# A change to a kernel

A Trainium2 kernel in raw Bass. Each change is traced through the code before it is run; then its result is given, and at the end why.

## The kernel

This version passes the check below. Parts that the changes do not touch are left out, as marked.

~~~python
import concourse.bass as bass
from concourse import mybir
from contextlib import ExitStack
F32, F16, I32 = mybir.dt.float32, mybir.dt.float16, mybir.dt.int32
ALU = mybir.AluOpType
ACT = mybir.ActivationFunctionType
AX = mybir.AxisListType.X
P = 128
C = 64
HEADS, HD = 4, 16
GROUP = 4
GE = GROUP * P
LO = 256
# ... lines 14 to 21 left out
class Pool2:
# ... lines 23 to 29 left out
    def sem(self, name):
        self.counters.append(self.nc.alloc_semaphore(f"{self.tag}_{name}"))
        return self.counters[-1]
    def sems(self, name, n=2):
        return [self.sem(f"{name}{k}") for k in range(n)]
    def passed(self, engine):
        if engine not in self.marks:
            self.marks[engine] = self.sem(f"passed_{engine}")
# ... lines 38 to 43 left out
class Steps:
    def __init__(self, eng, sem, base=0):
        self.eng, self.sem, self.base, self.n = eng, sem, base, 0
    def did(self, ins):
        ins.then_inc(self.sem, 1)
        self.n += 1
    def settle(self):
        self.eng.wait_ge(self.sem, self.base + self.n)
    def link(self, ins):
        self.did(ins)
        self.settle()
def need(eng, sem, value):
    if not (isinstance(value, int) and value == 0):
        eng.wait_ge(sem, value)
def repeat(eng, n, body):
    body(0)
    if n > 1:
        with eng.Fori(1, n) as i:
            body(i)
def setup(nc, k, d, io):
    T, HP, S = d["T"], d["HP"], d["S"]
# ... lines 65 to 87 left out
    after = t.sb("after", [P, 1])
# ... lines 89 to 91 left out
    loaded, wl, made, v_step, shifted, keyed, counted, summed = (
        t.sem(n) for n in ("loaded", "weights", "made", "v_step", "shifted", "keyed", "counted", "summed"))
    n_weights = 1 + 4 + 4 + 6 + 1 + 8 + 1 + 2 * GROUP
    with nc.Block() as block:
        @block.sync
        def _(sp):
# ... lines 98 to 100 left out
            sp.wait_ge(made, 1)
# ... lines 102 to 122 left out
        def _(g):
            nc.gpsimd.memset(k.w_kvx[:, :, :], 0.0)
            nc.gpsimd.memset(k.w_fc[:, :, :], 0.0)
            nc.gpsimd.memset(k.w_out[:, :, :], 0.0).then_inc(made, 1)
            nc.gpsimd.memset(k.ident[:, :], 0.0)
            nc.gpsimd.memset(k.ones[:, :], 1.0)
            nc.gpsimd.memset(tri[:, :], 1.0).then_inc(made, 1)
# ... lines 130 to 137 left out
            nc.gpsimd.memset(k.earlier[:, :], 1.0).then_inc(made, 1)
            g.wait_ge(made, 3)
            nc.gpsimd.affine_select(out=k.ident[:, :], in_=k.ident[:, :], compare_op=ALU.not_equal, fill=1.0,
                                    base=0, pattern=[[-1, P]], channel_multiplier=1)
            nc.gpsimd.affine_select(out=k.below[:, :], in_=tri[:, :], compare_op=ALU.is_gt, fill=0.0,
                                    base=0, pattern=[[1, P]], channel_multiplier=-1)
            last = k.earlier[:, GE - P:GE]
            nc.gpsimd.affine_select(out=last, in_=last, compare_op=ALU.is_gt, fill=0.0,
                                    base=0, pattern=[[-1, P]], channel_multiplier=1).then_inc(made, 1)
        @block.tensor
        def _(pe):
            pe.wait_ge(counted, 1)
            pe.wait_ge(made, 3)
            nc.tensor.matmul(ps[0:1, 0:4], k.ones[:, 0:1], drops[:, :], start=True, stop=True).then_inc(summed, 1)
        @block.vector
        def _(v):
            st = Steps(v, v_step)
# ... lines 155 to 161 left out
            st.did(nc.vector.tensor_tensor(drop[:, 1:T], key[:, 0:T - 1], key[:, 1:T], ALU.is_gt))
# ... lines 163 to 174 left out
class Digits:
    def __init__(self, nc, m, d, key):
        self.hi, self.lo = m.sb(f"hi_{key}", [P, d["T"]]), m.sb(f"lo_{key}", [P, d["T"]])
# ... lines 178 to 181 left out
def digits(nc, k, m, d, io, key):
    T, S = d["T"], d["S"]
# ... lines 184 to 191 left out
    loaded, step, stored = t.sem("loaded"), t.sem("step"), t.sem("stored")
    with nc.Block() as block:
        @block.sync
        def _(sp):
            sp.dma_start(ki[:, :], io[f"{key}_pt"]).then_inc(loaded, 16)
            sp.dma_start(ti[:, :], io[f"{key}_tp"]).then_inc(loaded, 16)
            sp.wait_ge(step, 2)
            sp.dma_start(g.hi_rows, hi16[:, :]).then_inc(stored, 16)
            sp.dma_start(g.key_rows, kf[:, :]).then_inc(stored, 16)
            sp.wait_ge(stored, 32)
        @block.vector
        def _(v):
            st = Steps(v, step)
# ... lines 205 to 210 left out
            nc.vector.tensor_copy(g.hi[:, :], dig[:, 0, :])
            nc.vector.tensor_copy(g.lo[:, :], dig[:, 1, :])
    t.close()
def one_hots(nc, k, g, at, lo_out, hi_out):
    nc.vector.tensor_scalar(lo_out, k.iota_lo[:, :], g.lo[:, bass.ds(at, 1)], None, ALU.is_equal)
    return nc.vector.tensor_scalar(hi_out, k.iota_hi[:, :, :], g.hi[:, bass.ds(at, 1)], None, ALU.is_equal)
class Counting:
    H = 14
    def __init__(self, nc, k, t, d, key):
# ... lines 220 to 223 left out
        self.hot, self.used = t.sem("count_hot"), t.sem("count_used")
    def vector(self, v, i, lo, hi):
        for j in range(lo, hi):
            if not isinstance(i, int) or i > 0:
# ... lines 228 to 230 left out
    def tensor(self, pe, i, lo, hi):
        for j in range(lo, hi):
            pe.wait_ge(self.hot, i * self.H + j + 1)
            for q in range(BLK):
                ins = self.nc.tensor.matmul(self.table[:, q * LO:(q + 1) * LO], self.hi1[:, j, q, :],
                                            self.lo1[:, j, :], start=False, stop=False, skip_group_check=True)
            ins.then_inc(self.used, 1)
def first_places(nc, k, t, d, key, counts, store_last):
    HP = d["HP"]
# ... lines 240 to 245 left out
    totals, based, step, last_ready, out_s = (t.sem(n) for n in ("totals", "based", "step", "last_ready", "out"))
    with nc.Block() as block:
        @block.vector
        def _(v):
            st = Steps(v, step)
# ... lines 251 to 254 left out
            st.did(nc.vector.tensor_tensor(start[:, :], run[:, :], count[:, :], ALU.subtract))
# ... lines 256 to 278 left out
class Messages:
    def __init__(self, nc, k, t, d, io):
# ... lines 281 to 293 left out
        self.s = {n: t.sems(n) for n in ("idx_in", "gathered", "x_used", "xT", "xT_sb", "tp", "out_ps", "out_used",
                                         "step", "pay_ready", "stored", "x_stored")}
        self.e = {n: t.sem(n) for n in ("ea_in", "h1_ps", "h1_sb", "h2_ps", "h2_sb", "w_ps", "w_sb", "kv_ps")}
        self.init = t.sem("init")
# ... lines 298 to 301 left out
    def attributes(self, sp, i):
        need(sp, self.e["h1_ps"], i)
        sp.sem_inc(self.t.passed("sp"), 1)
        sp.dma_start(self.ea[:, :], self.io["ea"][bass.ds(i, 1), :, :].rearrange("a p e -> p (a e)"))\
            .then_inc(self.e["ea_in"], 16)
    def sync(self, sp, i, next):
        for b in range(2):
            at = i * 2 * GROUP + b * GROUP
            need(sp, self.s["gathered"][b], i * 2 * GROUP * 16)
            sp.sem_inc(self.t.passed("sp"), 1)
            for side, key in enumerate(("src", "dst") if b == 0 else ("dst", "src")):
                sp.dma_start(self.idx[b][:, side, :], self.io[f"{key}_pt"][:, bass.ds(at, GROUP)])\
                    .then_inc(self.s["idx_in"][b], 16)
        if next:
            self.attributes(sp, i + 1)
    def gpsimd(self, g, i):
        for b in range(2):
            g.wait_ge(self.s["idx_in"][b], i * 32 + 32)
            need(g, self.s["x_used"][b], i)
            need(g, self.s["xT"][b], i)
# ... lines 322 to 328 left out
    def fc1(self, pe, i):
        pe.wait_ge(self.e["ea_in"], i * 16 + 16)
        need(pe, self.e["w_sb"], i)
# ... lines 332 to 341 left out
    def turn(self, pe, b, i):
        pe.wait_ge(self.s["gathered"][b], i * 128 + 128)
        if b == 0:
            need(pe, self.s["tp"][1], i)
        for q in range(GROUP):
            ins = self.nc.tensor.transpose(self.ps_x[b][:, q * P:(q + 1) * P], self.xg[b][:, q, :],
                                           self.k.ident[:, :])
        ins.then_inc(self.s["xT"][b], 1)
    def kv(self, pe, i):
        for b in range(2):
            pe.wait_ge(self.s["xT_sb"][b], i + 1)
            ins = self.nc.tensor.matmul(self.ps_x[0][:, :], self.k.w_kvx[:, b, :], self.xt[b][:, :], start=(b == 0),
                                        stop=(b == 1))
        ins.then_inc(self.e["kv_ps"], 1)
    def outputs(self, pe, b, i):
        pe.wait_ge(self.s["tp"][b], i + 1)
        if b == 0:
            need(pe, self.s["out_used"][1], i)
        else:
            pe.wait_ge(self.s["out_used"][0], i + 1)
        for q in range(GROUP):
            ins = self.nc.tensor.matmul(self.out_tile(q, 0, 3 * C), self.xt[b][:, q * P:(q + 1) * P],
                                        self.k.w_out[:, b, :], start=True, stop=True)
        ins.then_inc(self.s["out_ps"][b], 1)
    def tensor(self, pe, i, next, fill):
        self.turn(pe, 0, i)
        fill(0)
        self.turn(pe, 1, i)
        if next:
            self.fc1(pe, i + 1)
        self.kv(pe, i)
        fill(1)
        if next:
            self.fc2(pe, i + 1)
        self.outputs(pe, 0, i)
        if next:
            self.fc3(pe, i + 1)
        fill(2)
        self.outputs(pe, 1, i)
    def out_tile(self, q, lo, hi):
        return self.ps_o[:, q // 2, (q % 2) * 3 * C + lo:(q % 2) * 3 * C + hi]
    def store(self, act, i):
        for b in range(2):
            at = i * 2 * GROUP + b * GROUP
            act.wait_ge(self.s["pay_ready"][b], i + 1)
            act.sem_inc(self.t.passed("act"), 1)
            act.dma_start(self.k.d_pay_rows[:, bass.ds(at, GROUP), 0:XD], self.pay[b][:, :, C:])\
                .then_inc(self.s["stored"][b], 16)
    def store_x(self, act, b, i):
        act.wait_ge(self.s["x_used"][b], i + 1)
        act.sem_inc(self.t.passed("act"), 1)
        act.dma_start(self.k.d_pay_rows[:, bass.ds(i * 2 * GROUP + b * GROUP, GROUP), XD:], self.xd[b][:, :, :])\
            .then_inc(self.s["x_stored"][b], 16)
    def silu(self, act, n, out, i):
        act.wait_ge(self.e[f"h{n}_ps"], i + 1)
        self.nc.scalar.activation(out[:, :], self.ps_e[:, :], ACT.Silu, bias=self.k.b_col[:, n - 1:n])\
            .then_inc(self.e[f"h{n}_sb"], 1)
    def filters(self, act, i):
        act.wait_ge(self.e["w_ps"], i + 1)
# ... lines 401 to 418 stand in the diff
            self.attributes(sp, 0)
        if pe:
            self.fc1(pe, 0)
            self.fc2(pe, 0)
            self.fc3(pe, 0)
        if act:
            self.silu(act, 1, self.h1, 0)
            self.silu(act, 2, self.h2, 0)
            self.filters(act, 0)
    def take(self, v, b, i):
        v.wait_ge(self.s["gathered"][b], i * 128 + 128)
        need(v, self.s["x_stored"][b], i * 16)
# ... lines 431 to 439 left out
    def payload(self, v, b, i):
        nc, k, s = self.nc, self.k, self.s
        st = Steps(v, s["step"][b], i)
        pay, qb = self.pay[b], self.qb[b]
        need(v, s["stored"][b], i * 16)
# ... lines 445 to 458 left out
                                qb[:, :, :].rearrange("p g (h c) -> p g h c", h=HEADS), AX, ALU.add)\
            .then_inc(s["pay_ready"][b], 1)
class FirstNodes:
    def __init__(self, nc, k, t, d, io, J):
        self.nc, self.k, self.t, self.J, self.R = nc, k, t, J, d["R"]
        self.x = t.sb("nodes_x", [P, J, C])
        self.cen = t.sb("nodes_cen", [P, J, C])
        self.sq = t.sb("nodes_sq", [P, J, C])
        self.res = t.sb("nodes_res", [P, J, XW])
        self.stat = t.sb("nodes_stat", [P, 4, J])
        self.eps = t.sb("nodes_eps", [P, 1])
        self.last = t.sb("nodes_last", [P, d["R"]])
        self.rows_in = io["x"].rearrange("(p r) c -> p r c", r=d["R"])
        self.rows_out = k.d_xt.rearrange("(a b) o -> a (b o)", b=XW)[0:d["N_PAD"], :]\
            .rearrange("(p r) c -> p r c", r=d["R"])
        (self.last_in, self.x_in, self.step, self.centred, self.squared, self.dev, self.made,
         self.stored) = (t.sem(f"nodes_{n}") for n in ("last_in", "x_in", "step", "centred", "squared", "dev",
                                                       "made", "stored"))
    def sync(self, sp, n, at, rows):
# ... lines 478 to 502 stand in the diff
        nc, st = self.nc, Steps(v, self.step, n * 4 + 3)
        v.wait_ge(self.dev, n + 1)
        need(v, self.stored, n * 16)
        st.did(nc.vector.reciprocal(self.stat[:, 3, 0:rows], self.stat[:, 2, 0:rows]))
        nc.vector.tensor_scalar(self.res[:, 0:rows, C], self.last[:, bass.ds(at, rows)], 1.0, None, ALU.mult)
        st.settle()
        nc.vector.tensor_tensor(self.res[:, 0:rows, 0:C], self.cen[:, 0:rows, :],
                                self.stat[:, 3, 0:rows].unsqueeze(2).to_broadcast([P, rows, C]), ALU.mult)\
            .then_inc(self.made, 1)
    def store(self, act, n, at, rows):
        act.wait_ge(self.made, n + 1)
        act.sem_inc(self.t.passed("act"), 1)
        act.dma_start(self.rows_out[:, bass.ds(at, rows), :], self.res[:, 0:rows, :]).then_inc(self.stored, 16)
def edges_and_nodes(nc, k, d, io):
    T, R = d["T"], d["R"]
    t = Pool2(nc, "msg")
# ... lines 519 to 526 stand in the diff
    ZR = R // A
    zeros = c.sb("zeros", [P, max(ZR, R - A * ZR), C])
    acc_rows = k.d_acc[0:d["N_PAD"], :].rearrange("(p r) c -> p r c", r=R)
    with nc.Block() as block:
        @block.sync
        def _(sp):
            m.begin(sp=sp)
            sp.wait_ge(zeroed, 2)
            def body(i):
                m.sync(sp, i, True)
                sp.dma_start(acc_rows[:, bass.ds(i * ZR, ZR), :], zeros[:, 0:ZR, :]).then_inc(zero_s, 16)
            repeat(sp, A, body)
            if R > A * ZR:
                sp.dma_start(acc_rows[:, A * ZR:R, :], zeros[:, 0:R - A * ZR, :]).then_inc(zero_s, 16)
            for rows in (k.d_acc[d["N_PAD"]:d["SPARE"], :], *(z[d["E_PAD"]:d["E_PAD"] + P, :] for z in k.d_z)):
                sp.dma_start(rows, zeros[:, 0, :]).then_inc(zero_s, 16)
            sp.wait_ge(zero_s, 16 * (A + (R > A * ZR) + 1 + len(k.d_z)))
        @block.gpsimd
        def _(g):
            repeat(g, A, lambda i: m.gpsimd(g, i))
        @block.tensor
        def _(pe):
# ... lines 549 to 551 left out
            repeat(pe, A, lambda i: m.tensor(pe, i, True, lambda n: counting.tensor(pe, i, cuts[n], cuts[n + 1])))
        @block.scalar
        def _(act):
            m.begin(act=act)
            repeat(act, A, lambda i: m.scalar(act, i, True))
        @block.vector
        def _(v):
# ... lines 559 to 563 left out
            def body(i):
                for b in range(2):
                    m.take(v, b, i)
                    counting.vector(v, i, b * Counting.H // 2, (b + 1) * Counting.H // 2)
                m.multiply(v, i)
                for b in range(2):
                    m.payload(v, b, i)
            repeat(v, A, body)
    first_places(nc, k, c, d, "src", counting.table, True)
    c.close()
    f = Pool2(nc, "nodes")
    nodes = FirstNodes(nc, k, f, d, io, J)
    init = f.sem("init")
    with nc.Block() as block:
        @block.sync
# ... lines 579 to 591 stand in the diff
                m.gpsimd(g, i)
        @block.tensor
        def _(pe):
            with pe.Fori(A, m.N - 1) as i:
                m.tensor(pe, i, True, lambda n: None)
            m.tensor(pe, m.N - 1, False, lambda n: None)
# ... lines 598 to 616 stand in the diff
        @block.vector
# ... lines 618 to 637 stand in the diff
    def __init__(self, nc, k, t, d, key, payload, width, dt, out):
        two = range(2)
        HP = d["HP"]
        self.nc, self.k, self.t, self.g, self.key = nc, k, t, k.digits[key], k.key[key]
        self.N, self.HP, self.payload, self.out = d["S"] // 2, HP, payload, out
        self.hi_b = [t.sb(f"hi_b{b}", [HP, GE], F16) for b in two]
        self.key_b = [t.sb(f"key_b{b}", [P, GE]) for b in two]
        self.pay = [t.sb(f"pay{b}", [P, GROUP, width], dt) for b in two]
        self.hi_t = [t.sb(f"hi_t{b}", [HP, BLK, GE], F16) for b in two]
        self.lo1 = [t.sb(f"lo1{b}", [P, GROUP, LO], F16) for b in two]
        self.hi1 = [t.sb(f"hi1{b}", [P, GROUP, BLK, HP], F16) for b in two]
        self.next = t.sb("next", [HP, KEYS_PER_PART], I32)
        self.low = [t.sb(f"low{b}", [HP, KEYS_PER_PART], F16) for b in two]
# ... lines 651 to 661 left out
        self.zeroed, self.started, self.whole = t.sem("zeroed"), t.sem("started"), t.sem("next_made")
    def sync(self, sp, i):
        s, g = self.s, self.g
        for b in range(2):
            at = i * 2 + b
            need(sp, s["prepared"][b], i)
            sp.sem_inc(self.t.passed("sp"), 1)
            sp.dma_start(self.hi_b[b][:, :], g.hi_rows[bass.ds(at, 1), :].to_broadcast([self.HP, GE]))\
                .then_inc(s["rows_in"][b], 16)
            sp.dma_start(self.key_b[b][:, :], g.key_rows[bass.ds(at, 1), :].to_broadcast([P, GE]))\
                .then_inc(s["rows_in"][b], 16)
            need(sp, s["scattered"][b], i * GROUP * 16)
            sp.sem_inc(self.t.passed("sp"), 1)
            sp.dma_start(self.pay[b][:, :, :], self.payload[:, bass.ds(i * 2 * GROUP + b * GROUP, GROUP), :])\
                .then_inc(s["pay_in"][b], 16)
    def scalar(self, act, b, n):
        s, nc = self.s, self.nc
        if b == 0:
            need(act, s["updated"][1], n)
            act.wait_ge(self.started, 1)
        else:
            act.wait_ge(s["updated"][0], n + 1)
        need(act, s["looked"][b], n)
        need(act, s["split"][1 - b], n + b)
        nc.scalar.activation(self.next[:, :], self.table[:, :], ACT.Copy).then_inc(self.whole, 1)
        act.wait_ge(self.whole, n * 2 + (b + 1))
        by = self.next[:, :].bitcast(mybir.dt.uint8).rearrange("p (c b) -> p c b", b=4)
        nc.scalar.activation(self.low[b][:, :], by[:, :, 0], ACT.Copy)
        nc.scalar.activation(self.high[b][:, :], by[:, :, 1], ACT.Copy, scale=256.0).then_inc(s["split"][b], 1)
    def begin(self, pe):
        pe.wait_ge(self.zeroed, 1)
        for half in (self.g.start_hi, self.g.start_lo):
            for q in range(0, KEYS_PER_PART, 512):
                ins = self.nc.tensor.matmul(self.table[:, q:q + 512], self.ident16[0:self.HP, 0:self.HP],
                                            half[:, q:q + 512], start=False, stop=False, skip_group_check=True)
        ins.then_inc(self.started, 1)
    def update(self, pe, b, n):
# ... lines 699 to 701 left out
        for g in range(GROUP):
            for q in range(BLK):
                ins = nc.tensor.matmul(self.table[:, q * LO:(q + 1) * LO], self.hi1[b][:, g, q, :],
                                       self.lo1[b][:, g, :], start=False, stop=False, skip_group_check=True)
        ins.then_inc(s["updated"][b], 1)
    def lookup(self, pe, b, n):
        s, nc = self.s, self.nc
        need(pe, s["reduced"][b], n)
        for g in range(GROUP):
            m = 0
            for part in (self.low[b], self.high[b]):
                for q in range(BLK):
                    ins = nc.tensor.matmul(self.look[b][:, g, :], self.hi_t[b][:, q, g * P:(g + 1) * P],
                                           part[:, q * LO:(q + 1) * LO], start=(m == 0), stop=(m == 2 * BLK - 1))
                    m += 1
        ins.then_inc(s["looked"][b], 1)
# ... lines 718 to 720 left out
    def prepare(self, v, b, n):
        s, nc = self.s, self.nc
        v.wait_ge(s["rows_in"][b], n * 32 + 32)
        need(v, s["looked"][b], n)
        need(v, s["pos_ready"][b], n)
# ... lines 726 to 731 left out
        need(v, s["prepared"][1 - b], n + b)
        for g in range(GROUP):
            at = n * 2 * GROUP + (b * GROUP + g)
            w = (g + 1) * P
            ins = nc.vector.scalar_tensor_tensor(self.same[:, g, 0:w], self.key_b[b][:, 0:w],
                                                 self.key[:, bass.ds(at, 1)], self.k.earlier[:, GE - w:],
                                                 ALU.is_equal, ALU.mult, accum_out=self.rank[b][:, g:g + 1])
        ins.then_inc(s["prepared"][b], 1)
    def reduce(self, v, b, n):
        s, nc = self.s, self.nc
        v.wait_ge(s["looked"][b], n + 1)
        need(v, s["reduced"][1 - b], n + b)
        for g in range(GROUP):
            ins = nc.vector.tensor_tensor_reduce(out=self.hit[:, g, :], in0=self.lo1[b][:, g, :],
                                                 in1=self.look[b][:, g, :], scale=1.0, scalar=0.0, op0=ALU.mult,
                                                 op1=ALU.add, accum_out=self.base[b][:, g:g + 1])
        ins.then_inc(s["reduced"][b], 1)
        v.wait_ge(s["reduced"][b], n + 1)
        need(v, s["scattered"][b], n * GROUP * 16)
# ... lines 751 to 764 left out
def sort_payload(nc, k, d, io):
    m = Pool2(nc, "dst")
    entered = m.sem("entered")
# ... lines 768 to 787 left out
    zeroed, copied = c.sem("zeroed"), c.sem("copied")
    steps = d["T"] // Counting.H
    with nc.Block() as block:
# ... lines 791 to 795 left out
        def _(v):
            nc.vector.memset(counting.table[:, :], 0.0).then_inc(zeroed, 1)
            repeat(v, steps, lambda i: counting.vector(v, i, 0, Counting.H))
        @block.tensor
        def _(pe):
            pe.wait_ge(zeroed, 1)
            repeat(pe, steps, lambda i: counting.tensor(pe, i, 0, Counting.H))
# ... lines 803 to 806 left out
    with nc.Block() as block:
        @block.sync
        def _(sp):
            repeat(sp, p.N, lambda i: p.sync(sp, i))
        @block.scalar
        def _(act):
            def body(i):
                for b in range(2):
                    p.scalar(act, b, i)
            repeat(act, p.N, body)
        @block.tensor
        def _(pe):
            p.begin(pe)
            def body(i):
                for b in range(2):
                    p.update(pe, b, i)
                    p.lookup(pe, b, i)
            repeat(pe, p.N, body)
        @block.vector
        def _(v):
            p.zero()
            def body(i):
                p.prepare(v, 0, i)
                if not isinstance(i, int) or i > 0:
                    p.reduce(v, 1, i - 1)
                p.prepare(v, 1, i)
                p.reduce(v, 0, i)
            repeat(v, p.N, body)
            p.reduce(v, 1, p.N - 1)
        @block.gpsimd
        def _(g):
            def body(i):
                for b in range(2):
                    p.gpsimd(g, b, i)
            repeat(g, p.N, body)
# ... lines 842 to 844 left out
def final_nodes(nc, k, d, io):
    R, J = d["R"], d["J"]
    SLOTS = 4
    N = R // J // SLOTS
    t = Pool2(nc, "final")
    slots = range(SLOTS)
    xin = [t.sb(f"x{b}", [P, J, XW]) for b in slots]
    acc = [t.sb(f"acc{b}", [P, J, C]) for b in slots]
    cen = [t.sb(f"cen{b}", [P, J, C]) for b in slots]
    sq = [t.sb(f"sq{b}", [P, J, C]) for b in slots]
    stat = [t.sb(f"stat{b}", [P, 4, J]) for b in slots]
    eps = t.sb("eps", [P, 1])
    s = {n: t.sems(n, SLOTS) for n in ("in", "step", "sum", "centred", "squared", "dev", "scale", "res", "stored")}
    init = t.sem("init")
    xt_nodes = k.d_xt.rearrange("(a b) o -> a (b o)", b=XW)[0:d["N_PAD"], :].rearrange("(p r) c -> p r c", r=R)
    acc_nodes = k.d_acc[0:d["N_PAD"], :].rearrange("(p r) c -> p r c", r=R)
    out_nodes = io["out"].rearrange("(p r) c -> p r c", r=R)
    with nc.Block() as block:
        @block.sync
        def _(sp):
            def body(n):
                for b in slots:
                    at = n * SLOTS * J + b * J
                    need(sp, s["centred"][b], n)
                    sp.sem_inc(t.passed("sp"), 1)
                    sp.dma_start(xin[b][:, :, :], xt_nodes[:, bass.ds(at, J), :]).then_inc(s["in"][b], 16)
                    sp.dma_start(acc[b][:, :, :], acc_nodes[:, bass.ds(at, J), :]).then_inc(s["in"][b], 16)
            repeat(sp, N, body)
        @block.gpsimd
        def _(g):
            def body(n):
                for b in slots:
                    at = n * SLOTS * J + b * J
                    g.wait_ge(s["res"][b], n + 1)
                    g.sem_inc(t.passed("pool"), 1)
                    g.dma_start(out_nodes[:, bass.ds(at, J), :], cen[b][:, :, :]).then_inc(s["stored"][b], 16)
            repeat(g, N, body)
            for b in slots:
                g.wait_ge(s["stored"][b], 16 * N)
        @block.scalar
        def _(act):
            act.wait_ge(init, 1)
            def body(n):
                for b in slots:
                    act.wait_ge(s["centred"][b], n + 1)
                    for j in range(J):
                        ins = nc.scalar.activation(sq[b][:, j, :], cen[b][:, j, :], ACT.Square,
                                                   accum_out=stat[b][:, 1, j:j + 1])
                    ins.then_inc(s["squared"][b], 1)
                    act.wait_ge(s["squared"][b], n + 1)
                    nc.scalar.activation(stat[b][:, 2, :], stat[b][:, 1, :], ACT.Sqrt, bias=eps[:, 0:1],
                                         scale=1.25 ** 2 / C).then_inc(s["dev"][b], 1)
            repeat(act, N, body)
        @block.vector
        def _(v):
            nc.vector.memset(eps[:, :], EPS).then_inc(init, 1)
            def centre(b, n):
                st = Steps(v, s["step"][b], n * 2)
                v.wait_ge(s["in"][b], n * 32 + 32)
                nc.vector.scalar_tensor_tensor(acc[b][:, :, :], acc[b][:, :, :], 0.2, xin[b][:, :, 0:C], ALU.mult,
                                               ALU.add).then_inc(s["sum"][b], 1)
                v.wait_ge(s["sum"][b], n + 1)
                st.link(nc.vector.tensor_reduce(stat[b][:, 0, :], acc[b][:, :, :], AX, ALU.add))
                st.link(nc.vector.tensor_scalar(stat[b][:, 0, :], stat[b][:, 0, :], 1.0 / C, None, ALU.mult))
                need(v, s["stored"][b], n * 16)
                nc.vector.tensor_tensor(cen[b][:, :, :], acc[b][:, :, :],
                                        stat[b][:, 0, :].unsqueeze(2).to_broadcast([P, J, C]), ALU.subtract)\
                    .then_inc(s["centred"][b], 1)
            def finish(b, n):
                v.wait_ge(s["dev"][b], n + 1)
                nc.vector.reciprocal(stat[b][:, 3, :], stat[b][:, 2, :]).then_inc(s["scale"][b], 1)
                v.wait_ge(s["scale"][b], n + 1)
                nc.vector.scalar_tensor_tensor(cen[b][:, :, :], cen[b][:, :, :], 1.25,
                                               stat[b][:, 3, :].unsqueeze(2).to_broadcast([P, J, C]), ALU.mult,
                                               ALU.mult)\
                    .then_inc(s["res"][b], 1)
            def body(n):
                for b in slots:
                    centre(b, n)
                    if b > 0:
                        finish(b - 1, n)
                    elif not isinstance(n, int) or n > 0:
                        finish(SLOTS - 1, n - 1)
            repeat(v, N, body)
            finish(SLOTS - 1, N - 1)
    t.close()
def segments(nc, k, d, g, tag):
    T = d["T"]
    t = Pool2(nc, f"seg_{tag}")
    before, after = t.sb("before", [P, 1]), t.sb("after", [P, 1])
# ... lines 935 to 937 left out
    v_step, shifted, ready = t.sem("v_step"), t.sem("shifted"), t.sem("ready")
    with nc.Block() as block:
# ... lines 940 to 946 left out
        def _(v):
            st = Steps(v, v_step)
# ... lines 949 to 951 left out
            st.did(nc.vector.tensor_tensor(g.cont[:, 1:T], g.key[:, 1:T], g.key[:, 0:T - 1], ALU.is_equal))
            st.did(nc.vector.tensor_tensor(g.last[:, 0:T - 1], g.key[:, 0:T - 1], g.key[:, 1:T], ALU.not_equal))
            st.link(nc.vector.tensor_scalar(g.lead[:, :], g.key[:, :], g.key[:, 0:1], None, ALU.is_equal))
            st.link(nc.vector.tensor_reduce(n_lead[:, :], g.lead[:, :], AX, ALU.add))
            st.did(nc.vector.tensor_scalar(g.whole[:, :], n_lead[:, :], float(T), None, ALU.is_equal))
            nc.vector.memset(g.end_lead[:, T - 1:T], 1.0)
            st.did(nc.vector.tensor_copy(g.end_lead[:, 0:T - 1], g.last[:, 0:T - 1]))
            st.link(nc.vector.scalar_tensor_tensor(rowf[:, :], n_lead[:, :], -1.0, k.place[:, 0:1], ALU.add, ALU.add))
            nc.vector.tensor_copy(g.row[:, :], rowf[:, :])
            st.did(nc.vector.tensor_tensor(g.end_lead[:, :], g.end_lead[:, :], g.lead[:, :], ALU.mult))
            v.wait_ge(shifted, 32)
            st.did(nc.vector.tensor_tensor(g.joins[:, :], g.key[:, 0:1], before[:, :], ALU.is_equal))
# ... lines 964 to 974 left out
def hand_over(nc, k, tag, width, state, carry, op, weight):
# ... lines 976 to 979 left out
    turned, wt_in, scanned, back = t.sem("turned"), t.sem("wt_in"), t.sem("scanned"), t.sem("back")
# ... lines 981 to 998 left out
def attention(nc, k, d, io):
    T, S = d["T"], d["S"]
# ... lines 1001 to 1008 left out
    loaded, keyed = a.sem("loaded"), a.sem("keyed")
# ... lines 1010 to 1026 left out
    step = a.sem("step")
    with nc.Block() as block:
        @block.vector
        def _(v):
            st = Steps(v, step)
            st.link(nc.vector.tensor_scalar(pen[:, :], g.cont[:, :], -1.0, BIG, ALU.add, ALU.mult))
            for h in range(HEADS):
                st.did(nc.vector.tensor_tensor_scan(top[:, h, :], pen[:, :], V[:, :, C + h], -BIG, ALU.add, ALU.max))
# ... lines 1035 to 1043 left out
    step, for_exp, exped = a.sem("step"), a.sem("for_exp"), a.sem("exped")
# ... lines 1045 to 1101 left out
class NodeRows:
    def __init__(self, nc, k, t, d, V, at65):
# ... lines 1104 to 1110 left out
        self.cen = t.sb("cen", [P, W, C])
        self.sq = t.sb("sq", [P, W, C])
        self.stat = t.sb("stat", [P, 4, W])
# ... lines 1114 to 1119 left out
        (self.xd_in, self.y_made, self.summed, self.mean, self.centred, self.squared, self.dev, self.scale,
         self.made, self.scattered) = (t.sem(f"rows_{n}") for n in ("xd_in", "y_made", "summed", "mean", "centred",
                                                                    "squared", "dev", "scale", "made", "scattered"))
    def sync(self, sp, n):
        need(sp, self.y_made, n)
        sp.sem_inc(self.t.passed("sp"), 1)
        sp.dma_start(self.xd[:, :, :], self.k.d_pay_rows[:, bass.ds(n * self.W, self.W), XD:])\
            .then_inc(self.xd_in, 16)
# ... lines 1128 to 1135 left out
    def turn(self, pe, b, n):
# ... lines 1137 to 1142 left out
        for q in range(GROUP):
            ins = self.nc.tensor.transpose(self.ps_t[:, q * P:(q + 1) * P], self.att[b][:, q, :], self.k.ident[:, :])
        ins.then_inc(self.s["turned"][b], 1)
# ... lines 1146 to 1149 left out
    def project(self, pe, b, n):
# ... lines 1151 to 1153 left out
        for q in range(GROUP):
            ins = self.nc.tensor.matmul(self.ps_y[:, b * GROUP + q, :], self.att_t[b][:, q * P:(q + 1) * P],
                                        self.k.w_proj[:, :], start=True, stop=True)
        ins.then_inc(self.s["proj"][b], 1)
    def centre(self, v, n):
        nc, mean = self.nc, self.stat[:, 0, :]
# ... lines 1160 to 1165 left out
        nc.vector.tensor_reduce(mean, self.y[:, :, :], AX, ALU.add).then_inc(self.summed, 1)
        v.wait_ge(self.summed, n + 1)
        nc.vector.tensor_scalar(mean, mean, 1.0 / C, None, ALU.mult).then_inc(self.mean, 1)
        v.wait_ge(self.mean, n + 1)
        need(v, self.made, n)
        nc.vector.tensor_tensor(self.cen[:, :, :], self.y[:, :, :],
                                mean.unsqueeze(2).to_broadcast([P, self.W, C]), ALU.subtract)\
            .then_inc(self.centred, 1)
    def square(self, act, n):
        nc = self.nc
        act.wait_ge(self.centred, n + 1)
        need(act, self.made, n)
        for j in range(self.W):
            ins = nc.scalar.activation(self.sq[:, j, :], self.cen[:, j, :], ACT.Square,
                                       accum_out=self.stat[:, 1, j:j + 1])
        ins.then_inc(self.squared, 1)
        act.wait_ge(self.squared, n + 1)
        nc.scalar.activation(self.stat[:, 2, :], self.stat[:, 1, :], ACT.Sqrt, bias=self.eps[:, 0:1], scale=1.0 / C)\
            .then_inc(self.dev, 1)
    def finish(self, v, n):
        nc = self.nc
        v.wait_ge(self.dev, n + 1)
        nc.vector.reciprocal(self.stat[:, 3, :], self.stat[:, 2, :]).then_inc(self.scale, 1)
        need(v, self.scattered, n * self.W * 16)
        nc.vector.tensor_scalar(self.idx[:, :], self.at65[:, bass.ds(n * self.W, self.W)], 1.0, None, ALU.mult)
        v.wait_ge(self.scale, n + 1)
        nc.vector.tensor_tensor(self.res[:, :, :], self.cen[:, :, :],
                                self.stat[:, 3, :].unsqueeze(2).to_broadcast([P, self.W, C]), ALU.mult)\
            .then_inc(self.made, 1)
    def gpsimd(self, g, n):
        g.wait_ge(self.made, n + 1)
# ... lines 1197 to 1201 left out
def rows_and_places(nc, k, d, io, V, g, carry, factor):
    a = Pool2(nc, "rows")
    rows = NodeRows(nc, k, a, d, V, g.at)
    places = Placing(nc, k, a, d, "src", io["rec"], 2, I32, k.d_rec_sorted)
    N = rows.N
    step, cols = a.sem("step"), a.sem("cols")
    FW = 4
    with nc.Block() as block:
        @block.sync
        def _(sp):
            def body(i):
                places.sync(sp, i)
                rows.sync(sp, i)
# ... lines 1215 to 1218 left out
            def body(i):
                for b in range(2):
                    places.update(pe, b, i)
                    rows.turn(pe, b, i)
                    places.lookup(pe, b, i)
                    rows.project(pe, b, i)
# ... lines 1225 to 1227 left out
            def body(i):
                places.scalar(act, 0, i)
                rows.copy(act, 0, i)
                places.scalar(act, 1, i)
                if not isinstance(i, int) or i > 0:
                    rows.square(act, i - 1)
                rows.copy(act, 1, i)
# ... lines 1235 to 1237 left out
        def _(v):
# ... lines 1239 to 1242 left out
            with v.Fori(0, (C + HEADS) // FW) as f:
                for q in range(FW):
                    col = V[:, :, bass.ds(f * FW + q, 1)].rearrange("p t o -> p (t o)")
                    ins = nc.vector.scalar_tensor_tensor(col, g.end_lead[:, :], carry[:, bass.ds(f * FW + q, 1)],
                                                         col, ALU.mult, ALU.add)
                ins.then_inc(cols, 1)
# ... lines 1249 to 1255 left out
            def body(i):
                later, more = not isinstance(i, int) or i > 0, not isinstance(i, int) or i < N - 1
                places.prepare(v, 0, i)
                if later:
                    places.reduce(v, 1, i - 1)
                    rows.centre(v, i - 1)
                places.prepare(v, 1, i)
                if more:
                    rows.weigh(v, 0, i + 1)
                places.reduce(v, 0, i)
                if later:
                    rows.finish(v, i - 1)
                if more:
                    rows.weigh(v, 1, i + 1)
# ... lines 1270 to 1276 left out
            def body(i):
                places.gpsimd(gp, 0, i)
                if not isinstance(i, int) or i > 0:
                    rows.gpsimd(gp, i - 1)
                places.gpsimd(gp, 1, i)
# ... lines 1282 to 1291 left out
        self.rows = [t.sb(f"rows{b}", [P, self.W, width]) for b in range(2)]
# ... lines 1293 to 1296 left out
        def body(n):
            for b in range(2):
                g.wait_ge(self.s["idx_made"][b], n + 1)
                need(g, self.s["copied"][b], n)
                g.sem_inc(self.t.passed("pool"), 1)
                for q in range(self.W):
                    g.indirect_dma_start(out=self.rows[b][:, q, :], out_offset=None, in_=table,
                                         in_offset=bass.IndirectOffsetOnAxis(ap=self.idx[b][:, q:q + 1], axis=0))\
                        .then_inc(self.s["gathered"][b], 16)
# ... lines 1306 to 1326 left out
        def body(n):
            ready(n)
            for b in range(2):
                act.wait_ge(s["copied"][b], self.N)
                need(act, s["scattered"][b], n * self.W * 16)
                act.sem_inc(self.t.passed("act"), 1)
                self.nc.scalar.activation(self.idx[b][:, :], at[:, bass.ds(self.tile(b, n), self.W)], ACT.Copy)
                self.nc.scalar.activation(self.rows[b][:, :, :], self.G[:, bass.ds(self.tile(b, n), self.W), 0:C],
                                          ACT.Copy).then_inc(s["staged"][b], 1)
        repeat(act, self.N, body)
    def scatter(self, g, table):
        def body(n):
            for b in range(2):
                g.wait_ge(self.s["staged"][b], n + 1)
                g.sem_inc(self.t.passed("pool"), 1)
                for q in range(self.W):
                    g.indirect_dma_start(out=table, in_=self.rows[b][:, q, :], in_offset=None,
                                         out_offset=bass.IndirectOffsetOnAxis(ap=self.idx[b][:, q:q + 1], axis=0))\
                        .then_inc(self.s["scattered"][b], 16)
# ... lines 1346 to 1348 left out
def layers(nc, k, d, io):
    T = d["T"]
    m = Pool2(nc, "lay")
    TC = 4 * Gathering.W
    CH = T // TC
    FW = 8
# ... lines 1355 to 1367 left out
    loaded, keyed = a.sem("loaded"), a.sem("keyed")
# ... lines 1369 to 1380 left out
    step = a.sem("step")
# ... lines 1382 to 1397 left out
    step, turned = a.sem("step"), a.sem("turned")
# ... lines 1399 to 1424 left out
    for layer in range(3):
# ... lines 1426 to 1437 left out
        begun, scanned, held, scaled, paired, added, stored = (
            a.sem(n) for n in ("begun", "scanned", "held", "scaled", "paired", "added", "stored"))
        zin_in = a.sems("zin_in")
        ended, turned, passed_on, back, weighed, got, fixed, done = (
            a.sem(n) for n in ("ended", "turned", "passed_on", "back", "weighed", "got", "fixed", "done"))
        with nc.Block() as block:
            @block.gpsimd
            def _(gp):
# ... lines 1446 to 1448 left out
                else:
                    gp.wait_ge(stored, 16 * CH)
# ... lines 1451 to 1464 left out
            def _(v):
# ... lines 1466 to 1468 left out
                def chunk(c, u, i):
                    lo = c * TC
# ... lines 1471 to 1474 left out
                    with v.Fori(0, C // FW) as f:
                        for q in range(FW):
                            col = G[:, bass.ds(lo, TC), bass.ds(f * FW + q, 1)].rearrange("p t o -> p (t o)")
                            ins = nc.vector.tensor_tensor_scan(col, g.cont[:, bass.ds(lo, TC)], col,
                                                               ends[:, bass.ds(f * FW + q, 1)], ALU.mult, ALU.add)
                        ins.then_inc(scanned, 1)
# ... lines 1481 to 1494 left out
                def body(i):
                    for u in range(2):
                        chunk(i * 2 + u, u, i)
# ... lines 1498 to 1516 left out
            def _(sp):
                if summing:
                    def body(i):
                        for u in range(2):
                            c = i * 2 + u
                            if not isinstance(i, int):
                                sp.wait_ge(added, c * 2 - 2)
                            elif c >= 2:
                                sp.wait_ge(added, 2 * (c - 1))
                            sp.sem_inc(a.passed("sp"), 1)
                            for n in range(2):
                                sp.dma_start(zin[u][n][:, :, :], z_rows[n][:, bass.ds(c * TC, TC), :])\
                                    .then_inc(zin_in[u], 16)
                    repeat(sp, CH // 2, body)
                else:
                    with sp.Fori(0, CH) as c:
                        sp.wait_ge(scaled, c + 1)
                        sp.sem_inc(a.passed("sp"), 1)
                        sp.dma_start(z_rows[layer][:, bass.ds(c * TC, TC), :], G[:, bass.ds(c * TC, TC), 0:C])\
                            .then_inc(stored, 16)
        a.close()
    m.close()
def build(nc, d, io):
    k = Pool2(nc, "k")
    N_PAD, E_PAD, T = d["N_PAD"], d["E_PAD"], d["T"]
# ... lines 1542 to 1594 left out
def kernel(**inputs):
# ... lines 1596 to 1601 left out
    io = {n: nc.dram_tensor(f"in_{n}", a.shape, _mybir.dt.from_np(a.dtype), kind="ExternalInput").ap()
          for n, a in arrays.items()}
    io["out"] = nc.dram_tensor("out_rows", (d["N_PAD"], C), F32, kind="ExternalOutput").ap()
# ... lines 1605 to 1607 left out
~~~

## The check

Each version is built for the chip and then run in the instruction-level simulator with its race detector on. The run must end, and the outputs must be finite and agree with the reference within bounds. A version can fail by a data race, a semaphore race, a deadlock, NaN or inf, wrong values, a read of memory that it has not written, or a refusal by the build. The simulator fills memory that was never written with NaN and refuses most reads of bytes that still belong to an earlier tile.

## Change 1, to the kernel above

~~~diff
--- before.py
+++ after.py
@@ -401,18 +401,23 @@
         need(act, self.s["tp"][1], i)
         self.nc.scalar.activation(self.w3[:, :], self.ps_e[:, :], ACT.Identity, bias=self.k.b_col[:, 2:3])\
             .then_inc(self.e["w_sb"], 1)
-    def scalar(self, act, i, next):
+    def scalar(self, act, i, next, fill=None):
         for b in range(2):
             act.wait_ge(self.s["xT"][b], i + 1)
             need(act, self.s["out_ps"][b], i)
             self.nc.scalar.activation(self.xt[b][:, :], self.ps_x[b][:, :], ACT.Copy).then_inc(self.s["xT_sb"][b], 1)
             self.store_x(act, b, i)
+            if fill and b == 0:
+                fill(0)
         if next:
             self.silu(act, 1, self.h1, i + 1)
         if not isinstance(i, int) or i > 0:
             self.store(act, i - 1)
         if next:
             self.silu(act, 2, self.h2, i + 1)
+        if fill:
+            fill(1)
+        if next:
             self.filters(act, i + 1)
     def begin(self, sp=None, pe=None, act=None):
         if sp:
@@ -478,25 +483,29 @@
         need(sp, self.centred, n)
         sp.sem_inc(self.t.passed("sp"), 1)
         sp.dma_start(self.x[:, 0:rows, :], self.rows_in[:, bass.ds(at, rows), :]).then_inc(self.x_in, 16)
-    def centre(self, v, n, rows):
+    def mean(self, v, n, rows):
         nc, st = self.nc, Steps(v, self.step, n * 4)
         x, mean = self.x[:, 0:rows, :], self.stat[:, 0, 0:rows]
         v.wait_ge(self.x_in, n * 16 + 16)
         st.link(nc.vector.tensor_tensor(x, x, self.k.b_proj[:, 0:1, :].to_broadcast([P, rows, C]), ALU.add))
         st.link(nc.vector.tensor_reduce(mean, x, AX, ALU.add))
-        st.link(nc.vector.tensor_scalar(mean, mean, 1.0 / C, None, ALU.mult))
+        st.did(nc.vector.tensor_scalar(mean, mean, 1.0 / C, None, ALU.mult))
+    def centre(self, v, n, rows):
+        nc, x, mean = self.nc, self.x[:, 0:rows, :], self.stat[:, 0, 0:rows]
+        v.wait_ge(self.step, n * 4 + 3)
         need(v, self.made, n)
         nc.vector.tensor_tensor(self.cen[:, 0:rows, :], x, mean.unsqueeze(2).to_broadcast([P, rows, C]),
                                 ALU.subtract).then_inc(self.centred, 1)
-    def scalar(self, act, n, rows):
+    def squares(self, act, n, lo, hi):
+        if lo == 0:
+            act.wait_ge(self.centred, n + 1)
+        for j in range(lo, hi):
+            ins = self.nc.scalar.activation(self.sq[:, j, :], self.cen[:, j, :], ACT.Square,
+                                            accum_out=self.stat[:, 1, j:j + 1])
+        ins.then_inc(self.squared, 1)
+    def deviation(self, act, n, rows):
         nc = self.nc
-        act.wait_ge(self.centred, n + 1)
-        need(act, self.made, n)
-        for j in range(rows):
-            ins = nc.scalar.activation(self.sq[:, j, :], self.cen[:, j, :], ACT.Square,
-                                       accum_out=self.stat[:, 1, j:j + 1])
-        ins.then_inc(self.squared, 1)
-        act.wait_ge(self.squared, n + 1)
+        act.wait_ge(self.squared, n * 2 + 2)
         nc.scalar.activation(self.stat[:, 2, 0:rows], self.stat[:, 1, 0:rows], ACT.Sqrt, bias=self.eps[:, 0:1],
                              scale=1.0 / C).then_inc(self.dev, 1)
     def finish(self, v, n, at, rows):
@@ -519,8 +528,8 @@
     m = Messages(nc, k, t, d, io)
     A = T // Counting.H
     B = m.N - A
-    J = R // B
-    rest = R - J * B
+    J = -(-R // B)
+    J_last = R - (B - 1) * J
     c = Pool2(nc, "count")
     counting = Counting(nc, k, c, d, "src")
     zeroed, zero_s = c.sem("zeroed"), c.sem("zero")
@@ -579,13 +588,11 @@
         def _(sp):
             sp.dma_start(nodes.last[:, :], k.d_last.rearrange("a b -> (a b)").rearrange("(p r) -> p r", r=R))\
                 .then_inc(nodes.last_in, 16)
-            def body(n, next=True):
+            def body(n, rows=J, next=True):
                 m.sync(sp, n + A, next)
-                nodes.sync(sp, n, n * J, J)
+                nodes.sync(sp, n, n * J, rows)
             repeat(sp, B - 1, body)
-            body(B - 1, False)
-            if rest:
-                nodes.sync(sp, B, B * J, rest)
+            body(B - 1, J_last, False)
         @block.gpsimd
         def _(g):
             with g.Fori(A, m.N) as i:
@@ -598,19 +605,25 @@
         @block.scalar
         def _(act):
             act.wait_ge(init, 1)
+            def nodes_before(n, part):
+                if not isinstance(n, int) or n > 0:
+                    if part == 0:
+                        nodes.squares(act, n - 1, 0, J // 2)
+                    else:
+                        nodes.squares(act, n - 1, J // 2, J)
+                        nodes.deviation(act, n - 1, J)
             def body(n, next=True):
-                m.scalar(act, n + A, next)
+                m.scalar(act, n + A, next, lambda part: nodes_before(n, part))
                 if not isinstance(n, int) or n > 0:
                     nodes.store(act, n - 1, (n - 1) * J, J)
-                nodes.scalar(act, n, J)
             repeat(act, B - 1, body)
             body(B - 1, False)
-            nodes.store(act, B - 1, (B - 1) * J, J)
             m.store(act, m.N - 1)
-            if rest:
-                nodes.scalar(act, B, rest)
-                nodes.store(act, B, B * J, rest)
-            act.wait_ge(nodes.stored, 16 * (B + (rest > 0)))
+            nodes.squares(act, B - 1, 0, J_last // 2)
+            nodes.squares(act, B - 1, J_last // 2, J_last)
+            nodes.deviation(act, B - 1, J_last)
+            nodes.store(act, B - 1, (B - 1) * J, J_last)
+            act.wait_ge(nodes.stored, 16 * B)
             for b in range(2):
                 act.wait_ge(m.s["stored"][b], 16 * m.N)
                 act.wait_ge(m.s["x_stored"][b], 16 * m.N)
@@ -618,20 +631,19 @@
         def _(v):
             nc.vector.memset(nodes.eps[:, :], EPS).then_inc(init, 1)
             v.wait_ge(nodes.last_in, 16)
-            def body(n):
+            def body(n, rows=J):
                 m.take(v, 0, n + A)
-                if not isinstance(n, int) or n > 0:
-                    nodes.finish(v, n - 1, (n - 1) * J, J)
-                nodes.centre(v, n, J)
+                nodes.mean(v, n, rows)
                 m.take(v, 1, n + A)
                 m.multiply(v, n + A)
                 for b in range(2):
                     m.payload(v, b, n + A)
-            repeat(v, B, body)
-            nodes.finish(v, B - 1, (B - 1) * J, J)
-            if rest:
-                nodes.centre(v, B, rest)
-                nodes.finish(v, B, B * J, rest)
+                if not isinstance(n, int) or n > 0:
+                    nodes.finish(v, n - 1, (n - 1) * J, J)
+                nodes.centre(v, n, rows)
+            repeat(v, B - 1, body)
+            body(B - 1, J_last)
+            nodes.finish(v, B - 1, (B - 1) * J, J_last)
     f.close()
     t.close()
 class Placing:
~~~

### Trace

1. Hunks in diff order.
- `Messages.scalar` gains `fill`. It is called with 0 after b == 0's copy and `store_x`, and with 1 between the second `silu` and `filters`.
- `FirstNodes.centre` is split into `mean` (three steps on `step`) and `centre` (waits `step`, `made`; increments `centred`). It touches `x`, `stat[:, 0]`, `cen`.
- `FirstNodes.scalar` becomes `squares` (two parts, each +1 on `squared`) and `deviation` (waits `n * 2 + 2`). The `need(act, self.made, n)` is removed.
- `J` is rounded up and `J_last` replaces `rest`.
- The sync block passes `rows` and drops the trailing call with B.
- The scalar block moves squares and deviation of n - 1 inside `m.scalar` of trip n, and the last ones after `m.store`.
- The vector block runs `mean(n)` early, then payload, then `finish(n-1)`, then `centre(n)`.

2. Trip counts. `A = T // Counting.H` with H = 14, and each Messages step covers `2 * GROUP` = 8 columns of T. `m.N` itself is in left-out lines, but `bass.ds(at, GROUP)` with `at = i * 2 * GROUP + b * GROUP` puts it at T / 8. For T = 56, N = 7, A = 4, B = 3; larger T gives a larger B in proportion. So n reaches at least 1 both in `repeat` and in `body(B - 1, J_last)`.

3. `J = -(-R // B)` and `J_last = R - (B - 1) * J`. Could `J_last` be zero or below, or `J // 2` be zero so that `ins` is unbound in `squares`? For example, R = 64 and B = 6 give J = 11, J_last = 9, halves 5 and 4. R is not printed, so neither bad case can be shown. Rounding up adds at most one row: 64 + 64 + 64 + XW + 4 floats, about 1 KiB per partition. The total cannot be formed.

4. Sync side. `nodes.sync(n)` does `need(sp, self.centred, n)` and then loads `x`. Trip 0 loads at once; trip 1 waits for centred 1, given by `centre(0)` after its read of `x`. The DMA's overwrite of `x` is therefore ordered. `m.sync` still comes before it. This side has no new cycle as long as `centre(0)` is reached.

5. Vector, trip 0. `take(0)` runs, then `mean(0)` with base 0. It waits x_in >= 16. The add is linked: step 1, wait 1. The reduce is linked: step 2, wait 2. The scale uses `did` only: step 3. Then `take(1)`, `multiply` and the payloads run, and `finish` is skipped. `centre(0)` waits `n * 4 + 3` = 3, which is met, so the mean is complete before it is read. It then gives centred 1. After trip 0, `step` is 3.

6. Does `step` match the base on trip 1? The base in `mean` is `n * 4` = 4. That value assumes four increments per earlier trip: three from `mean` and one from `finish`, whose line is `st = Steps(v, self.step, n * 4 + 3)` with a single `st.did(nc.vector.reciprocal(...))`. In the old vector body, `nodes.finish(v, n - 1, ...)` stood before `nodes.centre(v, n, J)`, so `step` was 4 on entry. In the new body, `nodes.mean(v, n, rows)` comes first and `finish(0)` stands after the payload loop. On entry to `mean(1)`, `step` is still 3.

7. Follow trip 1. The add in `mean(1)` raises `step` from 3 to 4. `link` calls `settle`, which is `self.eng.wait_ge(self.sem, self.base + self.n)` = wait_ge(step, 5). The remaining writers of this semaphore are the reduce and scale of `mean(1)`, `finish(0)` and later trips, all behind this wait on the vector queue. No other engine increments `nodes_step`: `squares`, `deviation`, `store` and `sync` use `squared`, `dev`, `stored` and `x_in`. The value stays at 4 and the wait never passes.

8. Is the wait reached? `mean(1)` needs x_in >= 32. SP gives that after centred 1 and after the Messages waits of its own trip, which depend on gathers already in the pipeline. `take(0, A + 1)` needs `gathered` of its own trip and `x_stored` of the previous trip. ACT issues `store_x` in `m.scalar` of that trip, before its later waits. So the vector engine does arrive at wait 5. Even if something held it earlier, the run would still stop.

9. Scalar side. `nodes_before(0, ...)` does nothing. On trip 1, `squares(0, 0, J // 2)` waits centred 1, which is met. The second half raises `squared` to 2 and `deviation(0)` waits `n * 2 + 2` = 2, so both halves of the accumulator columns are complete before the Sqrt. Then `nodes.store(0)` waits made 1, which only `finish(0)` gives, and that stands behind the stuck vector wait. ACT stops too.

10. Does dropping `need(act, self.made, n)` open a race? `squares(n)` waits centred n + 1. That comes from `centre(n)`, which follows `finish(n-1)`, and `finish(n-1)` waits dev n. So the Sqrt that read `stat[:, 1]` is finished before the next squares write it. `centre(n)` keeps `need(v, self.made, n)` before overwriting `cen`, which also puts it after the read in `finish(n-1)`. `mean(n)` overwrites `stat[:, 0]` only after x_in, which SP issues after centred n. These orders hold.

11. `squared` now gets two increments per trip, both from ACT, with one wait on the same queue for their total. No different set of increments can meet it. `stored` ends at 16 * B, matching B stores, so that count agrees.

12. Weighing. The remaining unknowns are R's split and the space total, and neither shows a fault. No race appears in the accesses before the stop. The mismatch of step 7 is certain on every schedule: the vector queue waits for 5 while only 4 can be reached, because `finish(0)`, the missing increment, sits behind that wait. The forecast is a deadlock on the second trip of the nodes block.

Verdict before the run: it deadlocks (chance of passing: 2 in 100).

### Result

The version deadlocked.

~~~text
DeadlockException: Deadlock detected!
simulate(): machine quiescent with 10 timeline(s) still parked — deadlock:
  Core 0: DVE waits for an instruction of its own.
  The program has branches, so an instruction said to be still to come may never run.
  Core 0: DVE is stuck at I-1739 (TensorReduce, kernel.py:491): nodes_nodes_step (Sem135) is 4 and must be >= 5. DVE I-1733 (TensorTensor, kernel.py:490) adds 1 on each pass of its loop, and DVE is stuck in that loop at I-1739; 8 more instructions would add to it.
  Core 0: PE is stuck at I-1363 (Matmult, kernel.py:336): msg_h1_sb (Sem126) is 30 and must be >= 31. ACT I-1497 (Activation, kernel.py:397) would add 1, but comes 5 instructions after I-1484, where ACT is stuck.
  Core 0: SP is stuck at I-1235 (EventSemaphore, just before kernel.py:485): nodes_nodes_centred (Sem136) is 1 and must be >= 2. DVE I-1855 (TensorTensor, kernel.py:497) would add 1, but comes 43 instructions after I-1739, where DVE is stuck; 1 more instruction would add to it.
  Core 0: ACT is stuck at I-1484 (EventSemaphore, just before kernel.py:393): msg_x_used1 (Sem105) is 29 and must be >= 30. DVE I-1746 (TensorTensor, kernel.py:436) would add 1, but comes 4 instructions after I-1739, where DVE is stuck; 1 more instruction would add to it.
  Core 0: PL is stuck at I-1298 (EventSemaphore, just before kernel.py:325): msg_x_used1 (Sem105) is 29 and mu
~~~

## Trying a fix

Steps 6 and 7 found this: DVE at line 491 sees `nodes_nodes_step` at 4 and needs 5. A repair must make each base match the new order; a separate semaphore for `finish` does so on every trip, the last included, leaving `mean` exactly three counts a trip.

~~~diff
--- before.py
+++ after.py
@@ -473,4 +473,5 @@
         self.stat = t.sb("nodes_stat", [P, 4, J])
         self.eps = t.sb("nodes_eps", [P, 1])
+        self.scaled = t.sem("nodes_scaled")
         self.last = t.sb("nodes_last", [P, d["R"]])
         self.rows_in = io["x"].rearrange("(p r) c -> p r c", r=d["R"])
@@ -485,5 +486,5 @@
         sp.dma_start(self.x[:, 0:rows, :], self.rows_in[:, bass.ds(at, rows), :]).then_inc(self.x_in, 16)
     def mean(self, v, n, rows):
-        nc, st = self.nc, Steps(v, self.step, n * 4)
+        nc, st = self.nc, Steps(v, self.step, n * 3)
         x, mean = self.x[:, 0:rows, :], self.stat[:, 0, 0:rows]
         v.wait_ge(self.x_in, n * 16 + 16)
@@ -493,5 +494,5 @@
     def centre(self, v, n, rows):
         nc, x, mean = self.nc, self.x[:, 0:rows, :], self.stat[:, 0, 0:rows]
-        v.wait_ge(self.step, n * 4 + 3)
+        v.wait_ge(self.step, n * 3 + 3)
         need(v, self.made, n)
         nc.vector.tensor_tensor(self.cen[:, 0:rows, :], x, mean.unsqueeze(2).to_broadcast([P, rows, C]),
@@ -510,5 +511,5 @@
                              scale=1.0 / C).then_inc(self.dev, 1)
     def finish(self, v, n, at, rows):
-        nc, st = self.nc, Steps(v, self.step, n * 4 + 3)
+        nc, st = self.nc, Steps(v, self.scaled, n)
         v.wait_ge(self.dev, n + 1)
         need(v, self.stored, n * 16)
~~~

On trip 1 `mean` starts at 3 and settles at 4 and 5, `centre` waits for 6, and `finish(0)` waits for 1 on its own semaphore. One more semaphore is allocated, a small risk when the message numbers them near 136. ACT's `deviation` of n - 1 needs only `centred` n, given a trip earlier, so no new cycle shows. A fault hidden behind the first stop remains possible. Chance of passing: 88 in 100.

The patched version passed the check.

The run confirms that the recounted bases let the block end with agreeing outputs; on a chip the patched version was not run. It cures the fault: each base equals the true count again, no order is added, and the price is one semaphore. In the forecast, "needs only `centred` n" is false: on ACT's queue `deviation` also stands behind `x_used`, `h1_ps`, `pay_ready` and `h2_ps`. No other printed place needs mending.

## Why change 1 failed

The rule comes from the code: `settle` waits for `self.base + self.n`, so a hard-coded base has to equal the increments already made at that point of the queue. Before the change, `nodes.finish(v, n - 1, ...)` ran just ahead of `nodes.centre(v, n, J)`, which made `n * 4` true on entry.

A chip would hang too: the Trainium skill's page "Debugging Trainium Hangs" names unsatisfiable semaphore waits as a cause.

The trace in hindsight. The forecast was right, and by the real cause: steps 6 and 7 decided it, and they hold.

Step 9 is false in "The second half raises `squared` to 2" and "Then `nodes.store(0)` waits made 1". On trip 1 ACT never gets that far. After `fill(0)` it reaches `store_x` for b = 1, whose `x_used` comes from `take(v, 1, ...)`, which stands behind `mean(1)`. The message has ACT there, with `msg_x_used1` at 29 and 30 needed.

Step 2 rested on left-out lines for `m.N`, with an invented T, and step 3 on an unprinted R. The pass of the patched version settles both doubts, space included, because it keeps the same `J` and buffers.

To carry over. When a block that increments a counting semaphore is moved past another block on the same queue, recount the semaphore at the entry of each block, on the first trip, on a later one and on any trip written out apart, and compare it with each hard-coded base.
